# A change to a kernel

A Trainium2 kernel in raw Bass. Each change is traced through the code before it is run; then its result is given, and at the end why.

## The inputs

From the reference program:

~~~python
kernel_name = 'mk_macaron_d2_jaxref_r8_7f5ae3'
~~~

The reference program's inputs, by name, type and shape:

~~~text
L0_attn_x: float32 [16, 256, 128]
L0_attn_Wsq: float32 [128, 128]
L0_attn_bsq: float32 [128]
L0_attn_Wsk: float32 [128, 128]
L0_attn_bsk: float32 [128]
L0_attn_Wsv: float32 [128, 128]
L0_attn_bsv: float32 [128]
L0_attn_Wg: float32 [16, 128]
L0_attn_bg: float32 [16]
L0_attn_Wq: float32 [128, 128]
L0_attn_bq: float32 [128]
L0_attn_Wk: float32 [128, 128]
L0_attn_bk: float32 [128]
L0_attn_Wv: float32 [128, 128]
L0_attn_bv: float32 [128]
L0_attn_Wo: float32 [128, 128]
L0_attn_bo: float32 [128]
L0_attn_temp: float32 [1, 16, 1, 1]
L0_ffn_W: float32 [128, 128]
L0_ffn_b: float32 [128]
L0_ffn_lora_down: float32 [4, 100]
L0_ffn_lora_up: float32 [50, 4]
L0_ffn_down_aux: float32 [100, 128]
L0_ffn_up_aux: float32 [128, 50]
L1_attn_Wq: float32 [128, 128]
L1_attn_Wk: float32 [128, 128]
L1_attn_Wv: float32 [128, 128]
L1_attn_Wg1: float32 [128, 16]
L1_attn_Wg2: float32 [16, 128]
L1_attn_bg2: float32 [128]
L1_attn_Wg: float32 [128, 128]
L1_attn_g_norm_w: float32 [8]
L1_attn_Wo: float32 [128, 128]
L1_ffn_w_q: float32 [128, 512]
L1_ffn_w_k: float32 [128, 512]
L1_ffn_w_gate: float32 [128, 64]
L1_ffn_value_experts: float32 [8, 8, 128, 64]
L1_ffn_output_experts: float32 [8, 8, 64, 128]
~~~

## The kernel

This version passes the check below. Parts that the changes do not touch are left out, as marked.

~~~python
from contextlib import ExitStack
import numpy as np
import concourse.bass as bass
from concourse import mybir
# ... lines 5 to 10 stand in the diff
P = 128
B, T, C = 16, 256, 128
TILES = T // P
LN_EPS = 1e-5
H, D = 16, 8
GLA_RANK = 16
# ... lines 17 to 22 stand in the diff
BLOCKS = 3
MASKED = -1e30
# ... lines 25 to 30 stand in the diff
class Chain:
    def __init__(self, eng, sem):
        self.eng, self.sem, self.base, self.n = eng, sem, 0, 0
    def link(self, ins, static=False):
        self.n += 1
        ins.then_inc(self.sem, 1)
        self.eng.wait_ge(self.sem, self.base + self.n)
        if static is not False:
            self.eng.memset(static[:], 0.0)
    def start(self, base):
        self.base, self.n = base, 0
def of(i, n=1, per=1):
    return (i + 1) * per + n
def before(i, n=1, per=1):
    return i * per + n
def credit(eng, sem, per=1):
    for _ in range(per):
        eng.nop().then_inc(sem, 1)
def ln_stats(dve, chain, s, x_tiles, tiles):
    for t in range(tiles):
        ins = dve.bn_stats(s.stats[:, t, :], x_tiles(t))
    chain.link(ins, static=s.scratch)
    for t in range(tiles):
        ins = dve.bn_aggr(s.mean_var[:, t, :], s.stats[:, t, :])
    chain.link(ins)
    dve.tensor_scalar(s.var_eps[:, 0:tiles], s.mean_var[:, 0:tiles, 1], LN_EPS, None,
                      ALU.add).then_inc(s.var_ready, 1)
def ln_apply(dve, s, x_tiles, tiles, n):
    wait(dve, s.rstd_ready, n + 1)
    wait(dve, s.norm_used, n)
    for t in range(tiles):
        ins = dve.tensor_scalar(s.norm[:, t, :], x_tiles(t), s.mean_var[:, t, 0:1], s.rstd[:, t:t + 1],
                                ALU.subtract, ALU.mult)
    ins.then_inc(s.norm_ready, 1)
def ln_power(pool, s, tiles, n):
    wait(pool, s.var_ready, n + 1)
# ... lines 67 to 72 stand in the diff
    s.var_eps = c.sb("var_eps", [P, tiles])
    s.rstd = c.sb("rstd", [P, tiles])
    s.norm = c.sb("norm", [P, tiles, C])
    s.scratch = c.sb("scratch", [P, 1])
    s.var_ready, s.rstd_ready, s.norm_ready, s.norm_used = c.sems(
# ... lines 78 to 80 left out
class Ctx:
# ... lines 82 to 88 left out
    def sb(self, name, shape, dt=F32):
        return self.stack.enter_context(self.nc.sbuf_tensor(f"{self.phase}_{name}", shape, dt))
    def sem(self, name):
        kept = self.k.sems.setdefault(self.kind, {})
# ... lines 93 to 95 left out
    def sems(self, *names):
        return [self.sem(name) for name in names]
def forget(pool, k, kind):
    for sem in k.sems[kind].values():
        pool.sem_clear(sem)
def phase_load(nc, k, dram):
    with Ctx(nc, k, "load") as c, nc.Block() as block:
# ... lines 103 to 118 left out
        t3 = c.sb("t3", [P, H])
# ... lines 120 to 129 left out
        def _(pool):
            pool.memset(k.minus_half[:], -0.5)
# ... lines 132 to 138 stand in the diff
            pe.wait_ge(loaded, 16 * (len(names) + 1))
            pe.wait_ge(made, 1)
# ... lines 141 to 150 left out
        def _(dve):
# ... lines 152 to 155 left out
            for t in range(TILES):
                dve.tensor_copy(k.bqk_rows[:, t, :], k.bank[3][:, 0:2 * C])
# ... lines 158 to 162 left out
            chain.link(dve.tensor_tensor(k.w_ffn[:], k.bank[2][:, 0:C], w["ffn_WT"][:], ALU.add))
            dve.tensor_scalar(k.w_ffn[:], k.w_ffn[:], 0.5, None, ALU.mult)
            dve.tensor_scalar(k.b_ffn[:], w["ffn_b"][:], 0.5, None, ALU.mult)
            dve.tensor_scalar(k.minus_bg[:], w["gla_bg"][:], -1.0, None, ALU.mult)
            dve.wait_ge(act_step, 4)
# ... lines 168 to 175 stand in the diff
        def _(act):
            act.wait_ge(temp_rows, 1)
# ... lines 178 to 180 left out
            act.activation(t2[:], t2[:], ACT.Exp, scale=-1.0).then_inc(act_step, 1)
            act.wait_ge(act_step, 3)
            act.activation(t2[:], t2[:], ACT.Ln, bias=1.0).then_inc(act_step, 1)
def phase_ffn(nc, k, name, kind="ffn"):
    steps = B * TILES // FFN_TILES
    with Ctx(nc, k, name, kind) as c, nc.Block() as block:
        s = Stage()
        s.minus_half = k.minus_half
        ln_buffers(s, c, FFN_TILES)
        nT = c.sb("nT", [P, FFN_TILES, P])
        nT_ready, y_ready, x_done = (c.sem(n) for n in ("nT_ready", "y_ready", "x_done"))
        dve_step = c.sem("dve_step")
        turned, y = k.bank[0], k.bank[1]
# ... lines 194 to 196 left out
        def _(dve):
# ... lines 198 to 201 left out
            with dve.Fori(0, steps) as i:
# ... lines 203 to 207 left out
                dve.tensor_tensor(x_now, x_now, y[:, :], ALU.add).then_inc(x_done, 1)
# ... lines 209 to 214 left out
        def _(pe):
            credit(pe, y_ready)
            with pe.Fori(0, steps) as i:
# ... lines 218 to 224 left out
                pe.wait_ge(x_done, before(i))
# ... lines 226 to 231 left out
        def _(act):
            credit(act, nT_ready)
            with act.Fori(0, steps) as i:
                act.wait_ge(s.norm_used, i + 1)
                act.wait_ge(y_ready, before(i))
                act.activation(nT[:].rearrange("p a c -> p (a c)"), turned[:, :], ACT.Copy).then_inc(nT_ready, 1)
def outer_and_scan(dve, s, v_banks, v_bias, n):
    dve.wait_ge(s.qkT_ready, of(n))
    dve.wait_ge(s.prod_ready, before(n, 2, 2))
    for chunk in range(D // 2):
        dve.wait_ge(s.v_ready, of(n, chunk + 1, D // 2))
        for e in (2 * chunk, 2 * chunk + 1):
# ... lines 244 to 248 left out
            ins.then_inc(s.kv_done, 1)
        if chunk == 0:
            dve.wait_ge(s.decay_ready, of(n))
        for e in (2 * chunk, 2 * chunk + 1):
            dve.wait_ge(s.kv_done, of(n, e + 1, D))
            dve.tensor_tensor_scan(s.M[:, e, :], s.decay[:], s.kv[:, e, :], 0.0, ALU.mult, ALU.add) \
               .then_inc(s.scan_done, 1)
def query_states(pool, s, n):
    half = D // 2
    pool.wait_ge(s.sum_ready, before(n))
    for j in range(2):
        pool.wait_ge(s.scan_done, of(n, half * (j + 1), D))
        e = slice(half * j, half * (j + 1))
        pool.tensor_tensor(s.prod[:, e, :], s.M[:, e, :], s.qT[:].unsqueeze(1).broadcast_to([P, half, T]),
                           ALU.mult).then_inc(s.prod_ready, 1)
def spread_values(pe, s, v_banks, w_v, n, banks_free):
    for chunk in range(D // 2):
        if chunk < 2:
            banks_free(chunk)
        else:
            pe.wait_ge(s.kv_done, of(n, 2 * (chunk - 1), D))
# ... lines 270 to 273 left out
def recurrence_buffers(s, c):
# ... lines 275 to 284 left out
    s.nT_ready, s.qkz_ready, s.qkT_ready, s.z_read, s.z_parts = c.sems(
        "nT_ready", "qkz_ready", "qkT_ready", "z_read", "z_parts")
    s.softplus_ready, s.decay_ready, s.v_ready, s.kv_done, s.scan_done = c.sems(
        "softplus_ready", "decay_ready", "v_ready", "kv_done", "scan_done")
    s.prod_ready, s.sum_ready, s.act_step, s.dve_step = c.sems(
        "prod_ready", "sum_ready", "act_step", "dve_step")
# ... lines 291 to 294 left out
def phase_mixer(nc, k, name, kind="mixer"):
    w = k.w
    with Ctx(nc, k, name, kind) as c, nc.Block() as block:
        s = Stage()
        s.minus_half = k.minus_half
# ... lines 300 to 332 stand in the diff
                pe.wait_ge(s.nT_ready, before(n))
                for t in range(TILES):
                    ins = pe.transpose(misc[:, t * P:(t + 1) * P], s.norm[:, t, :], w["ident"][:])
                ins.then_inc(s.norm_used, 1)
                pe.wait_ge(s.nT_ready, of(n))
                pe.wait_ge(s.qk_sb, before(n))
                pe.matmul(proj[:, 0:T], w["mix_q"][:], s.nT[:], start=True, stop=True)
                pe.matmul(proj[:, T:2 * T], w["mix_k"][:], s.nT[:], start=True, stop=True)
# ... lines 341 to 351 stand in the diff
                pe.wait_ge(s.hT_ready, of(n))
                for t in range(TILES):
# ... lines 354 to 369 stand in the diff
                    pe.wait_ge(s.kp_ready, of(i))
                if h == 2:
# ... lines 372 to 393 stand in the diff
                    ins = pe.transpose(misc[:, T + t * P:T + (t + 1) * P], s.on[:, t, :], w["ident"][:])
                ins.then_inc(s.on_turned, 1)
            def output(i):
                pe.wait_ge(s.onT_ready, of(i))
                for t in range(TILES):
                    out = o_bank[:, t * C:(t + 1) * C]
# ... lines 400 to 406 stand in the diff
                project(i + 1)
# ... lines 408 to 415 stand in the diff
                turn_qk(i + 1)
# ... lines 417 to 427 stand in the diff
                act.activation(s.kT[:], proj[:, T:2 * T], ACT.Identity, bias=w["mix_bk"][:])
                act.activation(s.qT[:], proj[:, 0:T], ACT.Identity, bias=w["mix_bq"][:]).then_inc(s.qkT_ready, 1)
                act.activation(s.z_relu[:], score_bank[2][:, 0:T], ACT.Relu, bias=w["mix_bg"][:])
                act.activation(s.z_exp[:], score_bank[2][:, 0:T], ACT.Abs, bias=w["mix_bg"][:]).then_inc(s.z_read, 1)
                act.wait_ge(s.z_read, of(n))
                chain.link(act.activation(s.z_exp[:], s.z_exp[:], ACT.Exp, scale=-1.0))
                act.activation(s.z_exp[:], s.z_exp[:], ACT.Ln, bias=1.0).then_inc(s.z_parts, 1)
                act.wait_ge(s.softplus_ready, of(n))
                act.activation(s.decay[:], s.softplus[:], ACT.Exp, scale=-1.0).then_inc(s.decay_ready, 1)
            def h_copy(n):
                act.wait_ge(s.sum_ready, of(n))
                act.activation(s.hT[:], v_banks[1][:, 0:T], ACT.Copy).then_inc(s.hT_ready, 1)
# ... lines 440 to 492 stand in the diff
                ln_stats(dve, chain, s, x_tile(k, n), TILES)
# ... lines 494 to 524 stand in the diff
            qk_rows(0)
# ... lines 526 to 532 stand in the diff
                qk_rows(i + 1)
# ... lines 534 to 540 stand in the diff
    SEL = TILES * NE
    SPREADS = PAIRS * NE // 2
    with Ctx(nc, k, name, kind) as c, nc.Block() as block:
        s = Stage()
        s.minus_half = k.minus_half
# ... lines 546 to 558 left out
        s.parts = c.sb("parts", [P, TILES, PARTS * EH])
        s.partsT = c.sb("partsT", [PARTS * EH, T], BF16)
        s.onehotT = c.sb("onehotT", [EH * NE, T], BF16)
        s.probs = c.sb("probs", [P, EH, CAUSAL])
        s.coef = c.sb("coef", [P, TILES * EH])
        s.o = c.sb("o", [P, TILES * EH, EK])
        s.oT = c.sb("oT", [P, PAIRS, T])
        s.picked = c.sb("picked", [P, 3, 2, T])
        s.taken = c.sb("taken", [P, SEL])
        s.nT_ready, s.q_psum, s.q_ready, s.k_psum, s.k_ready = c.sems(
            "nT_ready", "q_psum", "q_ready", "k_psum", "k_ready")
        s.logits_psum, s.gate_exp_ready, s.onehot_ready, s.rows_ready, s.max_done = c.sems(
            "logits_psum", "gate_exp_ready", "onehot_ready", "rows_ready", "max_done")
        s.parts_ready, s.small_turned, s.small_ready, s.experts_ready, s.selected = c.sems(
            "parts_ready", "small_turned", "small_ready", "experts_ready", "selected")
        s.gated, s.scores_ready, s.exp_done, s.o_psum, s.o_ready = c.sems(
            "gated", "scores_ready", "exp_done", "o_psum", "o_ready")
        s.o_turned, s.oT_ready, s.spread_ready, s.picked_ready, s.picked_used = c.sems(
            "o_turned", "oT_ready", "spread_ready", "picked_ready", "picked_used")
        s.x_done, s.dve_step = c.sems(
            "x_done", "dve_step")
        two, experts, misc, o_banks = k.bank[0:2], k.bank[2:4], k.bank[4], k.bank[5:8]
# ... lines 581 to 584 left out
        def o_group(b):
            first, count = b * OBANK, min(OBANK, results - b * OBANK)
            return first, count, o_banks[b][:, 0:count * (EK + 1)].rearrange("p (r e) -> p r e", e=EK + 1)
        @block.tensor
        def _(pe):
            for sem, per in ((s.q_psum, 2), (s.k_psum, 2), (s.logits_psum, 1), (s.rows_ready, EH), (s.small_turned, 1),
                             (s.experts_ready, SEL), (s.scores_ready, EH), (s.o_psum, 1), (s.o_turned, 1),
                             (s.spread_ready, SPREADS), (s.picked_used, SPREADS)):
                credit(pe, sem, per)
# ... lines 594 to 630 left out
            def scores(i, h):
                if h == 0:
                    pe.wait_ge(s.small_ready, of(i))
                if h >= 2:
                    pe.wait_ge(s.exp_done, of(i, h - 1, EH))
# ... lines 636 to 659 left out
            def weigh(i):
                pe.wait_ge(s.gated, of(i, 2, 2))
                pe.wait_ge(s.exp_done, of(i, EH, EH))
                pe.wait_ge(s.x_done, before(i))
                for h in range(EH):
                    value = [k.values[:, t, h, :] for t in range(TILES)]
                    pe.matmul(o_of(h, EK + 1), s.probs[:, h, 0:P], value[0], start=True, stop=True)
                    pe.matmul(o_of(EH + h, EK + 1), s.probs[:, h, P:2 * P], value[0], start=True, stop=False)
                    ins = pe.matmul(o_of(EH + h, EK + 1), s.probs[:, h, 2 * P:3 * P], value[1], start=False, stop=True)
                ins.then_inc(s.o_psum, 1)
            def turn_o(i):
                pe.wait_ge(s.o_ready, of(i))
                pe.wait_ge(s.k_ready, of(i + 1, 2, 2))
                for p in range(PAIRS):
                    for t in range(TILES):
                        at = (p % 2) * T + t * P
# ... lines 676 to 719 left out
        def _(act):
# ... lines 721 to 726 left out
            def projected(n, psum, dst, ready, scale):
                for b in range(2):
                    act.wait_ge(psum, of(n, b + 1, 2))
                    act.activation(dst[:, 2 * b:2 * b + 2, :].rearrange("p g t -> p (g t)"), experts[b][:, :], ACT.Copy,
                                   scale=scale).then_inc(ready, 1)
            def front(n):
# ... lines 733 to 736 left out
                act.activation(s.gates[:].rearrange("p r e -> p (r e)"), misc[:, T:T + TILES * EH * NE], ACT.Exp,
                               scale=-1.0).then_inc(s.gate_exp_ready, 1)
            front(0)
            with act.Fori(0, B) as i:
# ... lines 741 to 750 left out
                ins.then_inc(s.oT_ready, 1)
        @block.gpsimd
        def _(pool):
            credit(pool, s.gated, TILES)
            ln_power(pool, s, TILES, 0)
            with pool.Fori(0, B) as i:
                ln_power(pool, s, TILES, i + 1)
                for t in range(TILES):
                    pool.wait_ge(s.selected, of(i, NE * (t + 1), SEL))
                    pool.tensor_tensor(k.values[:, t, :, 0:EK], k.values[:, t, :, 0:EK],
                                       s.top_gate[:, t * EH:(t + 1) * EH].unsqueeze(2).broadcast_to([P, EH, EK]),
                                       ALU.mult).then_inc(s.gated, 1)
        @block.vector
        def _(dve):
            for sem, per in ((s.max_done, EH), (s.parts_ready, 1), (s.selected, SEL), (s.o_ready, 1), (s.picked_ready, SPREADS),
                             (s.x_done, 1), (s.onehot_ready, 1)):
                credit(dve, sem, per)
# ... lines 768 to 771 left out
            def route(n):
                wide = [P, TILES * EH, NE]
                dve.wait_ge(s.gate_exp_ready, of(n))
# ... lines 775 to 780 left out
                dve.tensor_tensor(s.onehot[:].rearrange("p t h e -> p (t h) e"), w["rank"][:],
                                  s.best[:].unsqueeze(2).broadcast_to(wide), ALU.is_equal).then_inc(s.onehot_ready, 1)
# ... lines 783 to 793 left out
            first = chain.n
            with dve.Fori(0, B) as i:
# ... lines 796 to 808 left out
                dve.tensor_copy(s.parts[:, :, (PARTS - 1) * EH:PARTS * EH], s.shift[:]).then_inc(s.parts_ready, 1)
# ... lines 810 to 824 left out
                dve.wait_ge(s.oT_ready, of(i))
                for g in range(SPREADS):
                    dve.wait_ge(s.spread_ready, of(i, g + 1, SPREADS))
                    dve.wait_ge(s.picked_used, of(i, g - 2, SPREADS))
                    dve.tensor_tensor(s.picked[:, g % 3], two[g % 2][:, :].rearrange("p (j t) -> p j t", t=T),
                                      s.oT[:, g // (NE // 2), :].unsqueeze(1).broadcast_to([P, 2, T]), ALU.mult).then_inc(s.picked_ready, 1)
# ... lines 831 to 834 left out
                ins.then_inc(s.x_done, 1)
                assert chain.n == 16, chain.n
def phase_gla(nc, k, name, kind="gla"):
    w = k.w
    with Ctx(nc, k, name, kind) as c, nc.Block() as block:
        s = Stage()
        s.minus_half = k.minus_half
        ln_buffers(s, c, TILES)
        recurrence_buffers(s, c)
        s.low = c.sb("low", [GLA_RANK, T])
        s.gate_exp = c.sb("gate_exp", [P, TILES * C])
# ... lines 846 to 859 stand in the diff
        o_heads = o_bank[:, 0:TILES * C].rearrange("p (t e h) -> p t h e", t=TILES, e=D)
        @block.tensor
        def _(pe):
            for sem, per in ((s.v_ready, D // 2), (s.sum_ready, 1), (s.qkz_ready, 1), (s.low_psum, 1),
                             (s.gate_psum, 1), (s.on_turned, 1), (s.out_ready, 1)):
                credit(pe, sem, per)
            def project(n):
# ... lines 867 to 877 left out
                pe.wait_ge(s.low_ready, of(n))
                pe.matmul(z_bank[:, T:2 * T], w["gla_g2"][:], s.low[:], start=True, stop=True).then_inc(s.qkz_ready, 1)
                spread_values(pe, s, v_banks, w["gla_v"], n,
                              lambda chunk: pe.wait_ge(s.kv_done, before(n, D // 2 + 2 * (chunk + 1), D)))
                pe.wait_ge(s.gate_ready, before(n))
# ... lines 883 to 885 left out
            def sum_states(n):
                pe.wait_ge(s.prod_ready, of(n, 2, 2))
                pe.wait_ge(s.on_ready, before(n))
                for t in range(TILES):
                    for e in range(D):
                        at = t * C + e * H
                        ins = pe.matmul(o_bank[:, at:at + H], s.prod[:, e, t * P:(t + 1) * P], w["sum_dh"][:], start=True, stop=True)
                ins.then_inc(s.sum_ready, 1)
            def output(i):
                pe.wait_ge(s.gated_ready, of(i))
                for t in range(TILES):
                    ins = pe.transpose(misc[:, T + t * P:T + (t + 1) * P], s.gated[:, t, :], w["ident"][:])
                ins.then_inc(s.on_turned, 1)
                pe.wait_ge(s.onT_ready, of(i))
                pe.wait_ge(s.x_done, before(i))
                for t in range(TILES):
                    ins = pe.matmul(out_bank[:, t * C:(t + 1) * C], s.onT[:, t * P:(t + 1) * P], w["gla_o"][:], start=True, stop=True)
                ins.then_inc(s.out_ready, 1)
            project(0)
            sum_states(0)
            with pe.Fori(0, B) as i:
                project(i + 1)
                output(i)
                sum_states(i + 1)
# ... lines 910 to 920 stand in the diff
                act.activation(s.low[:], z_bank[0:GLA_RANK, 0:T], ACT.Copy).then_inc(s.low_ready, 1)
                act.wait_ge(s.qkz_ready, of(n))
                act.activation(s.kT[:], proj[:, T:2 * T], ACT.Copy)
                act.activation(s.qT[:], proj[:, 0:T], ACT.Copy).then_inc(s.qkT_ready, 1)
                act.activation(s.z_relu[:], z_bank[:, T:2 * T], ACT.Relu, bias=k.minus_bg[:], scale=-1.0)
                act.activation(s.z_exp[:], z_bank[:, T:2 * T], ACT.Abs, bias=w["gla_bg"][:]).then_inc(s.z_read, 1)
                act.wait_ge(s.z_read, of(n))
                chain.link(act.activation(s.z_exp[:], s.z_exp[:], ACT.Exp, scale=-1.0))
                act.activation(s.z_exp[:], s.z_exp[:], ACT.Ln, bias=1.0).then_inc(s.z_parts, 1)
                act.wait_ge(s.softplus_ready, of(n))
                act.activation(s.decay[:], s.softplus[:], ACT.Exp, scale=-1.0 / GLA_NORM).then_inc(s.decay_ready, 1)
                act.wait_ge(s.gate_psum, of(n))
                act.activation(s.gate_exp[:], gate_bank[:, 0:TILES * C], ACT.Exp, scale=-1.0).then_inc(s.gate_exp_ready, 1)
            def square(n):
                act.wait_ge(s.sum_ready, of(n))
# ... lines 936 to 950 stand in the diff
                pool.tensor_tensor(s.softplus[:], s.z_relu[:], s.z_exp[:], ALU.add).then_inc(s.softplus_ready, 1)
            ln_power(pool, s, TILES, 0)
            softplus(0)
# ... lines 954 to 961 stand in the diff
                softplus(i + 1)
                query_states(pool, s, i + 1)
# ... lines 964 to 992 stand in the diff
                ins.then_inc(s.on_ready, 1)
                outer_and_scan(dve, s, v_banks, None, i + 1)
# ... lines 995 to 1001 stand in the diff
        @block.sync
        def _(sp):
            sp.dma_start(out.rearrange("b (t p) c -> p (b t) c", p=P), k.x[:, 0:B * TILES, :]).then_inc(stored, 16)
            sp.wait_ge(stored, 16)
def build(nc, dram, out):
    k = Stage()
    k.sems, k.stack = {}, ExitStack()
    with k.stack, Ctx(nc, k, "all") as c:
        k.bank = [c.stack.enter_context(nc.psum_tensor(f"bank{i}", [P, 512], F32)) for i in range(8)]
        k.x = c.sb("x", [P, B * TILES + FFN_TILES, C])
        k.w = {n: c.sb("w_" + n, list(a.shape), a.dtype) for n, a in dram.items() if n != "x"}
        k.minus_half = c.sb("minus_half", [P, 64])
        k.ones_row = c.sb("ones_row", [1, P])
        k.w_ffn = c.sb("w_ffn", [P, C])
        k.b_ffn = c.sb("b_ffn", [1, C])
# ... lines 1017 to 1027 stand in the diff
        phase_mixer(nc, k, "mixer")
        phase_ffn(nc, k, "ffn_b")
        phase_moe(nc, k, "moe_a")
# ... lines 1031 to 1035 left out
        return np.repeat(w.reshape(C, H, D).transpose(0, 2, 1), D, axis=2)
# ... lines 1037 to 1091 left out
~~~

## The check

Each version is built for the chip and then run in the instruction-level simulator with its race detector on. The run must end, and the outputs must be finite and agree with the reference within bounds. A version can fail by a data race, a semaphore race, a deadlock, NaN or inf, wrong values, a read of memory that it has not written, or a refusal by the build. The simulator fills memory that was never written with NaN and refuses most reads of bytes that still belong to an earlier tile. The race detector takes semaphore waits and drains, with what follows from them, as order. Queue order serves between TensorE's matmuls and transposes, except in the row-tile case below; on another engine it does not order a compute instruction's write after an earlier compute instruction's read, whatever the distance. It also counts as data races, when nothing orders them, two engines on one PSUM bank and 32-partition quadrant, reads included; two matmuls from different row tiles of one tiling mode into one bank and quadrant; and two Pool instructions in which different Q7 cores both read or both write the same 16 partitions, the cores being counted from each operand's start partition. A wait on an engine's compute instruction covers its earlier compute instructions. Most reads of SBUF or PSUM bytes last written under another tensor's name are refused, padding included.

## Change 1, to the kernel above

~~~diff
--- before.py
+++ after.py
@@ -5,6 +5,7 @@
 ALU = mybir.AluOpType
 ACT = mybir.ActivationFunctionType
 F32 = mybir.dt.float32
+F32R = mybir.dt.float32r
 BF16 = mybir.dt.bfloat16
 U32 = mybir.dt.uint32
 AX_X = mybir.AxisListType.X
@@ -17,6 +18,10 @@
 GLA_NORM = 16.0
 RMS_EPS = 1e-5
 L2_FLOOR = 1e-24
+ROOT_SCALE = 2.0 ** 18
+LANES = P // 32
+GROUPS = H // LANES
+SPLIT = 4
 EXP_SAFE = 80.0
 EH, EK, NE = 8, 64, 8
 PAIRS = EH // 2
@@ -25,6 +30,7 @@
 PARTS = 3
 OBANK = 6
 FFN_TILES = 4
+LOG_EXP_SET = "natural_log_exp_and_others"
 def wait(eng, sem, value):
     if not (isinstance(value, int) and value <= 0):
         eng.wait_ge(sem, value)
@@ -67,6 +73,15 @@
     wait(pool, s.norm_ready, n)
     pool.tensor_tensor(s.rstd[:, 0:tiles], s.var_eps[:, 0:tiles], s.minus_half[:, 0:tiles],
                        ALU.pow).then_inc(s.rstd_ready, 1)
+def root_guess(act, chain, s, z, n):
+    act.wait_ge(s.z_ready, of(n))
+    chain.link(act.activation(s.guess[:], z[:], ACT.Ln))
+    act.activation(s.guess[:], s.guess[:], ACT.Exp, scale=-0.5).then_inc(s.guess_ready, 1)
+def refine_root(dve, chain, s, z, n):
+    dve.wait_ge(s.guess_ready, of(n))
+    chain.link(dve.tensor_tensor(s.rs[:], s.guess[:], z[:], ALU.mult))
+    chain.link(dve.scalar_tensor_tensor(s.rs[:], s.rs[:], -0.5, s.guess[:], ALU.mult, ALU.mult))
+    return dve.scalar_tensor_tensor(s.rs[:], s.rs[:], 1.5, s.guess[:], ALU.add, ALU.mult)
 def ln_buffers(s, c, tiles):
     s.stats = c.sb("stats", [P, tiles, 6])
     s.mean_var = c.sb("mean_var", [P, tiles, 2])
@@ -132,7 +147,6 @@
             pool.memset(k.x[:, B * TILES:, :], 0.0)
             pool.memset(k.vaug[:], 1.0)
             pool.memset(k.values[:], 1.0)
-            pool.memset(k.qk_pad[:], 0.0)
             pool.memset(k.ones_row[:], 1.0).then_inc(made, 1)
         @block.tensor
         def _(pe):
@@ -168,8 +182,8 @@
             chain.link(dve.tensor_tensor(t3[:], t2[:], t1[:], ALU.add))
             dve.tensor_scalar(k.exp_shift[:], t3[:], EXP_SAFE, 0.0, ALU.subtract, ALU.max)
             for t in range(TILES):
-                dve.memset(k.l2_scale[:, t, H:2 * H], 1.0)
-                ins = dve.tensor_copy(k.l2_scale[:, t, 0:H], t3[:])
+                dve.memset(k.l2_scale[:, 1, t, :], ROOT_SCALE ** 0.5)
+                ins = dve.tensor_scalar(k.l2_scale[:, 0, t, :], t3[:], ROOT_SCALE ** 0.5, None, ALU.mult)
             chain.link(ins)
             chain.link(dve.tensor_scalar(k.exp_shift[:], k.exp_shift[:], -1.0, None, ALU.mult))
         @block.scalar
@@ -300,33 +314,36 @@
         ln_buffers(s, c, TILES)
         recurrence_buffers(s, c)
         s.hT = c.sb("hT", [P, T])
-        s.qk = c.sb("qk", [P, TILES, 2 * H, D])
-        s.qk_sq = c.sb("qk_sq", [P, TILES, 2 * H, D])
-        s.ss = c.sb("ss", [P, TILES * 2 * H])
-        s.rs = c.sb("rs", [P, TILES * 2 * H])
-        s.qp = c.sb("qp", [P, H // 4, T])
-        s.kp = c.sb("kp", [P, H // 4, T])
-        s.probs = c.sb("probs", [P, 3, 2 * T])
+        s.qk = c.sb("qk", [P, 2, TILES, C])
+        s.qk_sq = c.sb("qk_sq", [P, 2, TILES, C])
+        s.ss = c.sb("ss", [P, 2 * TILES * H])
+        s.guess = c.sb("guess", [P, 2 * TILES * H])
+        s.rs = c.sb("rs", [P, 2 * TILES * H])
+        s.parts = c.sb("parts", [P, 2, TILES * H, SPLIT, D], F32R)
+        s.qp = c.sb("qp", [P, GROUPS, T], F32R)
+        s.kp = c.sb("kp", [P, GROUPS, T], F32R)
+        s.probs = c.sb("probs", [P, 2 * LANES, 2 * T])
+        s.oT = c.sb("oT", [P, GROUPS, T])
         s.rden = c.sb("rden", [P, TILES, H, 1])
         s.on = c.sb("on", [P, TILES, C])
         s.onT = c.sb("onT", [P, T])
         s.hT_ready, s.qk_rows, s.v_rows, s.qk_sb, s.qk_sq_ready = c.sems(
             "hT_ready", "qk_rows", "v_rows", "qk_sb", "qk_sq_ready")
-        s.ss_ready, s.rs_ready, s.vaug_ready, s.qk_pad_ready, s.q_turned = c.sems(
-            "ss_ready", "rs_ready", "vaug_ready", "qk_pad_ready", "q_turned")
+        s.z_ready, s.guess_ready, s.vaug_ready, s.parts_ready, s.q_turned = c.sems(
+            "z_ready", "guess_ready", "vaug_ready", "parts_ready", "q_turned")
         s.k_turned, s.qp_ready, s.kp_ready, s.scores_ready, s.exp_done = c.sems(
             "k_turned", "qp_ready", "kp_ready", "scores_ready", "exp_done")
         s.pv_done, s.on_ready, s.on_turned, s.onT_ready, s.out_ready = c.sems(
             "pv_done", "on_ready", "on_turned", "onT_ready", "out_ready")
-        s.x_done, s.pool_step = c.sems(
-            "x_done", "pool_step")
+        s.x_done, s.normed, s.oT_ready, s.o_rows, s.q_high = c.sems(
+            "x_done", "normed", "oT_ready", "o_rows", "q_high")
         score_bank, o_bank, misc, proj, v_banks = k.bank[0:3], k.bank[3], k.bank[4], k.bank[5], k.bank[6:8]
-        o_view = o_bank[:, 0:TILES * H * (D + 1)].rearrange("p (t h e) -> p t h e", t=TILES, h=H)
+        o_rows = [score_bank[t][:, :].rearrange("p (h e) -> p h e", h=H) for t in range(TILES)]
         @block.tensor
         def _(pe):
             for sem, per in ((s.v_ready, D // 2), (s.sum_ready, 1), (s.qkz_ready, 1), (s.qk_rows, 1), (s.v_rows, 1),
-                             (s.q_turned, 1), (s.k_turned, 1), (s.scores_ready, H), (s.pv_done, H),
-                             (s.on_turned, 1), (s.out_ready, 1)):
+                             (s.q_turned, 1), (s.k_turned, 1), (s.scores_ready, H), (s.pv_done, GROUPS),
+                             (s.o_rows, 1), (s.on_turned, 1), (s.out_ready, 1)):
                 credit(pe, sem, per)
             def project(n):
                 pe.wait_ge(s.norm_ready, n + 1)
@@ -341,11 +358,12 @@
                 pe.matmul(score_bank[2][:, 0:T], w["mix_g"][:], s.nT[:], start=True, stop=True).then_inc(s.qkz_ready, 1)
                 spread_values(pe, s, v_banks, w["mix_v"], n,
                               lambda chunk: pe.wait_ge(s.kp_ready, before(n)))
-            def rows(n):
+            def sum_states(n):
                 pe.wait_ge(s.prod_ready, of(n, 2, 2))
                 for e in range(D):
                     ins = pe.matmul(v_banks[1][:, 0:T], w["sum_d"][:, e, :], s.prod[:, e, :], start=(e == 0), stop=(e == D - 1))
                 ins.then_inc(s.sum_ready, 1)
+            def rows(n):
                 for t in range(TILES):
                     ins = pe.matmul(v_banks[0][:, t * C:(t + 1) * C], s.nT[:, t * P:(t + 1) * P], w["v"][:], start=True, stop=True)
                 ins.then_inc(s.v_rows, 1)
@@ -354,16 +372,18 @@
                     ins = pe.matmul(proj[:, t * 2 * C:(t + 1) * 2 * C], s.hT[:, t * P:(t + 1) * P], w["qk"][:], start=True, stop=True)
                 ins.then_inc(s.qk_rows, 1)
             def turn_qk(n):
-                pe.wait_ge(s.qk_pad_ready, of(n))
+                pe.wait_ge(s.parts_ready, of(n))
                 pe.wait_ge(s.vaug_ready, of(n))
-                for banks, first, turned in ((score_bank, 0, s.q_turned), (v_banks, H, s.k_turned)):
-                    for g in range(H // 4):
+                for banks, which, turned in ((score_bank, 0, s.q_turned), (v_banks, 1, s.k_turned)):
+                    for g in range(GROUPS):
                         for t in range(TILES):
-                            at = (g % 2) * T + t * P
+                            at, first = (g % 2) * T + t * P, t * H + LANES * g
                             ins = pe.transpose(banks[g // 2][:, at:at + P],
-                                               k.qk_pad[:, t, first + 4 * g:first + 4 * g + 4, :].rearrange("p h e -> p (h e)"),
+                                               s.parts[:, which, first:first + LANES].rearrange("p h s e -> p (h s e)").bitcast(F32),
                                                w["ident"][:])
                     ins.then_inc(turned, 1)
+            def lane(j):
+                return slice(32 * j, 32 * (j + 1))
             def scores(i, h):
                 if h == 0:
                     pe.wait_ge(s.qp_ready, of(i))
@@ -372,22 +392,30 @@
                     pe.wait_ge(s.z_read, of(i + 1))
                 if h >= 3:
                     pe.wait_ge(s.exp_done, of(i, h - 2, H))
-                lane = slice(32 * (h % 4), 32 * (h % 4) + D)
                 for kt in range(TILES):
-                    ins = pe.matmul(score_bank[h % 3][:, kt * T:(kt + 1) * T], s.kp[lane, h // 4, kt * P:(kt + 1) * P],
-                                    s.qp[lane, h // 4, :], start=True, stop=True)
+                    ins = pe.matmul(score_bank[h % 3][:, kt * T:(kt + 1) * T], s.kp[lane(h % LANES), h // LANES, kt * P:(kt + 1) * P],
+                                    s.qp[lane(h % LANES), h // LANES, :], start=True, stop=True)
                 ins.then_inc(s.scores_ready, 1)
-            def weigh(i, h):
-                if h == 0:
+            def weigh(i, g):
+                if g == 0:
                     pe.wait_ge(s.x_done, before(i))
                     pe.wait_ge(s.vaug_ready, of(i))
-                pe.wait_ge(s.exp_done, of(i, h + 1, H))
-                for qt in range(TILES):
-                    for kt in range(TILES):
-                        at = kt * T + qt * P
-                        ins = pe.matmul(o_view[:, qt, h, :], s.probs[:, h % 3, at:at + P], k.vaug[:, kt, h, :],
+                if g >= 2:
+                    pe.wait_ge(s.oT_ready, of(i, g - 1, GROUPS))
+                pe.wait_ge(s.exp_done, of(i, LANES * (g + 1), H))
+                for kt in range(TILES):
+                    for j in range(LANES):
+                        h = LANES * g + j
+                        ins = pe.matmul(o_bank[lane(j), (g % 2) * T:(g % 2 + 1) * T], k.vaug[:, kt, h, :],
+                                        s.probs[:, h % (2 * LANES), kt * T:(kt + 1) * T],
                                         start=(kt == 0), stop=(kt == TILES - 1))
                 ins.then_inc(s.pv_done, 1)
+            def turn_back(i):
+                pe.wait_ge(s.oT_ready, of(i, GROUPS, GROUPS))
+                for t in range(TILES):
+                    for g in range(GROUPS):
+                        ins = pe.transpose(score_bank[t][:, g * P:(g + 1) * P], s.oT[:, g, t * P:(t + 1) * P], w["ident"][:])
+                ins.then_inc(s.o_rows, 1)
             def turn_o(i):
                 pe.wait_ge(s.on_ready, of(i))
                 for t in range(TILES):
@@ -400,7 +428,9 @@
                     pe.matmul(out, s.onT[:, t * P:(t + 1) * P], w["o"][:], start=True, stop=False)
                     ins = pe.matmul(out, k.ones_row[:], w["bo"][:], start=False, stop=True)
                 ins.then_inc(s.out_ready, 1)
+            lag = LANES + 1
             project(0)
+            sum_states(0)
             rows(0)
             turn_qk(0)
             with pe.Fori(0, B) as i:
@@ -408,8 +438,10 @@
                 for h in range(H + 2):
                     if h < H:
                         scores(i, h)
-                    if h >= 2:
-                        weigh(i, h - 2)
+                    if h >= lag and (h - lag) % LANES == 0:
+                        weigh(i, (h - lag) // LANES)
+                sum_states(i + 1)
+                turn_back(i)
                 rows(i + 1)
                 turn_o(i)
                 output(i)
@@ -417,11 +449,13 @@
         @block.scalar
         def _(act):
             for sem, per in ((s.nT_ready, 1), (s.qkT_ready, 1), (s.z_read, 1), (s.z_parts, 1), (s.decay_ready, 1),
-                             (s.exp_done, H), (s.hT_ready, 1), (s.onT_ready, 1), (s.qk_sq_ready, 1), (s.qp_ready, 1)):
+                             (s.exp_done, H), (s.hT_ready, 1), (s.onT_ready, 1), (s.qk_sq_ready, 1), (s.qp_ready, 1),
+                             (s.guess_ready, 1), (s.oT_ready, GROUPS), (s.q_high, 1)):
                 credit(act, sem, per)
+            nc.scalar.preload_act_table_set(LOG_EXP_SET)
             chain = Chain(act, s.act_step)
             def project(n):
-                chain.start(n)
+                chain.start(2 * n)
                 act.wait_ge(s.norm_used, n + 1)
                 act.activation(s.nT[:], misc[:, 0:T], ACT.Copy).then_inc(s.nT_ready, 1)
                 act.wait_ge(s.qkz_ready, of(n))
@@ -440,53 +474,61 @@
             def square(n):
                 act.wait_ge(s.qk_sb, of(n))
                 act.activation(s.qk_sq[:], s.qk[:], ACT.Square).then_inc(s.qk_sq_ready, 1)
+            def q_high(n):
+                act.wait_ge(s.normed, of(n))
+                act.activation(s.parts[:, 0, :, 0:2, :], s.qk[:, 0].rearrange("p t (h e) -> p (t h) e", e=D).unsqueeze(2)
+                               .broadcast_to([P, TILES * H, 2, D]), ACT.Copy).then_inc(s.q_high, 1)
             def q_copy(n):
                 act.wait_ge(s.q_turned, of(n))
                 for b in range(2):
                     ins = act.activation(s.qp[:, 2 * b:2 * b + 2, :].rearrange("p g t -> p (g t)"), score_bank[b][:, :], ACT.Copy)
                 ins.then_inc(s.qp_ready, 1)
+            def o_copy(i, g):
+                act.wait_ge(s.pv_done, of(i, g + 1, GROUPS))
+                act.activation(s.oT[:, g, :], o_bank[:, (g % 2) * T:(g % 2 + 1) * T], ACT.Copy).then_inc(s.oT_ready, 1)
             project(0)
             h_copy(0)
             square(0)
+            root_guess(act, chain, s, s.ss, 0)
+            q_high(0)
             q_copy(0)
             with act.Fori(0, B) as i:
                 project(i + 1)
                 for h in range(H):
                     act.wait_ge(s.scores_ready, of(i, h + 1, H))
-                    act.wait_ge(s.pv_done, of(i, h - 2, H))
-                    act.activation(s.probs[:, h % 3, :], score_bank[h % 3][:, :], ACT.Exp,
+                    if h % LANES == 0:
+                        act.wait_ge(s.pv_done, of(i, h // LANES - 1, GROUPS))
+                    act.activation(s.probs[:, h % (2 * LANES), :], score_bank[h % 3][:, :], ACT.Exp,
                                    bias=k.exp_shift[:, h:h + 1]).then_inc(s.exp_done, 1)
+                    if h % LANES == LANES - 1 and h > LANES:
+                        o_copy(i, h // LANES - 1)
+                o_copy(i, GROUPS - 1)
                 h_copy(i + 1)
+                square(i + 1)
                 act.wait_ge(s.on_turned, of(i))
                 act.activation(s.onT[:], misc[:, T:2 * T], ACT.Copy).then_inc(s.onT_ready, 1)
-                square(i + 1)
+                root_guess(act, chain, s, s.ss, i + 1)
+                q_high(i + 1)
                 q_copy(i + 1)
         @block.gpsimd
         def _(pool):
             forget(pool, k, "ffn")
-            for sem, per in ((s.softplus_ready, 1), (s.prod_ready, 2), (s.rs_ready, 1)):
+            for sem, per in ((s.softplus_ready, 1), (s.prod_ready, 2)):
                 credit(pool, sem, per)
             def front(n):
                 pool.wait_ge(s.z_parts, of(n))
                 pool.tensor_tensor(s.softplus[:], s.z_relu[:], s.z_exp[:], ALU.add).then_inc(s.softplus_ready, 1)
                 query_states(pool, s, n)
-            def norms(n):
-                pool.wait_ge(s.ss_ready, of(n))
-                pool.tensor_tensor(s.rs[:], s.ss[:], s.minus_half[:, 0:TILES * 2 * H], ALU.pow).then_inc(s.pool_step, 1)
-                pool.wait_ge(s.pool_step, n + 1)
-                pool.tensor_tensor(s.rs[:], s.rs[:], k.l2_scale[:].rearrange("p t h -> p (t h)"), ALU.mult).then_inc(s.rs_ready, 1)
             ln_power(pool, s, TILES, 0)
             front(0)
             ln_power(pool, s, TILES, 1)
-            norms(0)
             with pool.Fori(0, B) as i:
                 front(i + 1)
                 ln_power(pool, s, TILES, i + 2)
-                norms(i + 1)
         @block.vector
         def _(dve):
-            for sem, per in ((s.kv_done, D), (s.scan_done, D), (s.qk_sb, 1), (s.vaug_ready, 1), (s.ss_ready, 1),
-                             (s.qk_pad_ready, 1), (s.kp_ready, 1), (s.on_ready, 1), (s.x_done, 1)):
+            for sem, per in ((s.kv_done, D), (s.scan_done, D), (s.qk_sb, 1), (s.vaug_ready, 1), (s.z_ready, 1),
+                             (s.normed, 1), (s.parts_ready, 1), (s.kp_ready, 1), (s.on_ready, 1), (s.x_done, 1)):
                 credit(dve, sem, per)
             chain = Chain(dve, s.dve_step)
             def norm_rows(n):
@@ -494,31 +536,43 @@
                 ln_apply(dve, s, x_tile(k, n), TILES, n)
             def qk_rows(n):
                 dve.wait_ge(s.qk_rows, of(n))
-                dve.tensor_tensor(s.qk[:].rearrange("p t h e -> p (t h e)"), proj[:, :],
-                                  k.bqk_rows[:].rearrange("p t c -> p (t c)"), ALU.add).then_inc(s.qk_sb, 1)
+                dve.tensor_tensor(s.qk[:].rearrange("p w t c -> p t w c"), proj[:, :].rearrange("p (t w c) -> p t w c", w=2, c=C),
+                                  k.bqk_rows[:].rearrange("p t (w c) -> p t w c", w=2), ALU.add).then_inc(s.qk_sb, 1)
                 dve.wait_ge(s.v_rows, of(n))
                 dve.tensor_tensor(k.vaug[:, :, :, 0:D].rearrange("p t h e -> p (t h) e"),
                                   v_banks[0][:, 0:TILES * C].rearrange("p (g e) -> p g e", e=D),
                                   k.bv_rows[:].rearrange("p t (h e) -> p (t h) e", e=D), ALU.add).then_inc(s.vaug_ready, 1)
+                heads = s.qk[:].rearrange("p w t (h e) -> p (w t h) e", e=D)
                 dve.wait_ge(s.qk_sq_ready, of(n))
-                chain.link(dve.tensor_reduce(s.ss[:], s.qk_sq[:].rearrange("p t h e -> p (t h) e"), AX_X, ALU.add))
-                dve.tensor_scalar(s.ss[:], s.ss[:], L2_FLOOR, None, ALU.max).then_inc(s.ss_ready, 1)
-                dve.wait_ge(s.rs_ready, of(n))
-                dve.tensor_tensor(k.qk_pad[:, :, :, 0:D].rearrange("p t h e -> p (t h) e"),
-                                  s.qk[:].rearrange("p t h e -> p (t h) e"),
-                                  s.rs[:].unsqueeze(2).broadcast_to([P, TILES * 2 * H, D]), ALU.mult).then_inc(s.qk_pad_ready, 1)
+                chain.link(dve.tensor_reduce(s.ss[:], s.qk_sq[:].rearrange("p w t (h e) -> p (w t h) e", e=D), AX_X, ALU.add))
+                dve.tensor_scalar(s.ss[:], s.ss[:], L2_FLOOR, ROOT_SCALE, ALU.max, ALU.mult).then_inc(s.z_ready, 1)
+                chain.link(refine_root(dve, chain, s, s.ss, n))
+                chain.link(dve.tensor_tensor(s.rs[:], s.rs[:], k.l2_scale[:].rearrange("p w t h -> p (w t h)"), ALU.mult))
+                dve.tensor_tensor(heads, heads, s.rs[:].unsqueeze(2).broadcast_to([P, 2 * TILES * H, D]),
+                                  ALU.mult).then_inc(s.normed, 1)
+                half = [P, TILES * H, 2, D]
+                q, kk = [s.qk[:, which].rearrange("p t (h e) -> p (t h) e", e=D).unsqueeze(2).broadcast_to(half)
+                         for which in range(2)]
+                dve.wait_ge(s.normed, of(n))
+                chain.link(dve.tensor_copy(s.parts[:, 1, :, 0:SPLIT:2, :], kk))
+                dve.tensor_tensor(s.parts[:, 1, :, 1:SPLIT:2, :], kk, s.parts[:, 1, :, 0:SPLIT:2, :].bitcast(F32), ALU.subtract)
+                dve.wait_ge(s.q_high, of(n))
+                dve.tensor_tensor(s.parts[:, 0, :, 2:SPLIT, :], q, s.parts[:, 0, :, 0:2, :].bitcast(F32),
+                                  ALU.subtract).then_inc(s.parts_ready, 1)
             def k_copy(n):
                 dve.wait_ge(s.k_turned, of(n))
                 for b in range(2):
                     ins = dve.tensor_copy(s.kp[:, 2 * b:2 * b + 2, :].rearrange("p g t -> p (g t)"), v_banks[b][:, :])
                 ins.then_inc(s.kp_ready, 1)
             def weighted(i):
-                dve.wait_ge(s.pv_done, of(i, H, H))
-                chain.link(dve.reciprocal(s.rden[:], o_view[:, :, :, D:D + 1]))
-                dve.tensor_tensor(s.on[:].rearrange("p t (h e) -> p (t h) e", e=D),
-                                  o_view[:, :, :, 0:D].rearrange("p t h e -> p (t h) e"),
-                                  s.rden[:].rearrange("p t h e -> p (t h) e").broadcast_to([P, TILES * H, D]),
-                                  ALU.mult).then_inc(s.on_ready, 1)
+                dve.wait_ge(s.o_rows, of(i))
+                for t in range(TILES):
+                    ins = dve.reciprocal(s.rden[:, t], o_rows[t][:, :, D:D + 1])
+                chain.link(ins)
+                for t in range(TILES):
+                    ins = dve.tensor_tensor(s.on[:, t, :].rearrange("p (h e) -> p h e", e=D), o_rows[t][:, :, 0:D],
+                                            s.rden[:, t].broadcast_to([P, H, D]), ALU.mult)
+                ins.then_inc(s.on_ready, 1)
             norm_rows(0)
             outer_and_scan(dve, s, v_banks, w["mix_bv"], 0)
             norm_rows(1)
@@ -526,7 +580,7 @@
             k_copy(0)
             first = chain.n
             with dve.Fori(0, B) as i:
-                chain.start(4 * i + first)
+                chain.start(9 * i + first)
                 outer_and_scan(dve, s, v_banks, w["mix_bv"], i + 1)
                 norm_rows(i + 2)
                 weighted(i)
@@ -534,7 +588,7 @@
                 dve.wait_ge(s.out_ready, of(i))
                 dve.tensor_tensor(x_seq(k, i), x_seq(k, i), o_bank[:, 0:TILES * C], ALU.add).then_inc(s.x_done, 1)
                 k_copy(i + 1)
-                assert chain.n == 4
+                assert chain.n == 9, chain.n
 def phase_moe(nc, k, name, kind="moe"):
     w = k.w
     CAUSAL = BLOCKS * P
@@ -846,14 +900,15 @@
         s.gate = c.sb("gate", [P, TILES * C])
         s.o_sq = c.sb("o_sq", [P, TILES, D, H])
         s.ms = c.sb("ms", [P, TILES * H])
+        s.guess = c.sb("guess", [P, TILES * H])
         s.rs = c.sb("rs", [P, TILES * H])
         s.on = c.sb("on", [P, TILES, C])
         s.gated = c.sb("gated", [P, TILES, C])
         s.onT = c.sb("onT", [P, T])
         s.low_psum, s.low_ready, s.gate_psum, s.gate_exp_ready, s.gate_ready = c.sems(
             "low_psum", "low_ready", "gate_psum", "gate_exp_ready", "gate_ready")
-        s.o_sq_ready, s.ms_ready, s.rs_ready, s.on_ready, s.gated_ready = c.sems(
-            "o_sq_ready", "ms_ready", "rs_ready", "on_ready", "gated_ready")
+        s.o_sq_ready, s.z_ready, s.guess_ready, s.on_ready, s.gated_ready = c.sems(
+            "o_sq_ready", "z_ready", "guess_ready", "on_ready", "gated_ready")
         s.on_turned, s.onT_ready, s.out_ready, s.x_done = c.sems(
             "on_turned", "onT_ready", "out_ready", "x_done")
         o_bank, out_bank, gate_bank, z_bank, misc, proj, v_banks = *k.bank[0:6], k.bank[6:8]
@@ -910,11 +965,13 @@
         @block.scalar
         def _(act):
             for sem, per in ((s.nT_ready, 1), (s.qkT_ready, 1), (s.z_read, 1), (s.z_parts, 1), (s.decay_ready, 1),
-                             (s.low_ready, 1), (s.gate_exp_ready, 1), (s.o_sq_ready, 1), (s.onT_ready, 1)):
+                             (s.low_ready, 1), (s.gate_exp_ready, 1), (s.o_sq_ready, 1), (s.onT_ready, 1),
+                             (s.guess_ready, 1)):
                 credit(act, sem, per)
+            nc.scalar.preload_act_table_set(LOG_EXP_SET)
             chain = Chain(act, s.act_step)
             def project(n):
-                chain.start(n)
+                chain.start(2 * n)
                 act.wait_ge(s.norm_used, n + 1)
                 act.activation(s.nT[:], misc[:, 0:T], ACT.Copy).then_inc(s.nT_ready, 1)
                 act.wait_ge(s.low_psum, of(n))
@@ -936,15 +993,17 @@
                 act.activation(s.o_sq[:].rearrange("p t e h -> p (t e h)"), o_bank[:, 0:TILES * C], ACT.Square).then_inc(s.o_sq_ready, 1)
             project(0)
             square(0)
+            root_guess(act, chain, s, s.ms, 0)
             with act.Fori(0, B) as i:
                 project(i + 1)
                 act.wait_ge(s.on_turned, of(i))
                 act.activation(s.onT[:], misc[:, T:2 * T], ACT.Copy).then_inc(s.onT_ready, 1)
                 square(i + 1)
+                root_guess(act, chain, s, s.ms, i + 1)
         @block.gpsimd
         def _(pool):
             forget(pool, k, "moe")
-            for sem, per in ((s.softplus_ready, 1), (s.prod_ready, 2), (s.rs_ready, 1), (s.gated_ready, 1)):
+            for sem, per in ((s.softplus_ready, 1), (s.prod_ready, 2), (s.gated_ready, 1)):
                 credit(pool, sem, per)
             def softplus(n):
                 pool.wait_ge(s.z_parts, of(n))
@@ -954,8 +1013,6 @@
             query_states(pool, s, 0)
             ln_power(pool, s, TILES, 1)
             with pool.Fori(0, B) as i:
-                pool.wait_ge(s.ms_ready, of(i))
-                pool.tensor_tensor(s.rs[:], s.ms[:], s.minus_half[:, 0:TILES * H], ALU.pow).then_inc(s.rs_ready, 1)
                 pool.wait_ge(s.on_ready, of(i))
                 pool.tensor_tensor(s.gated[:].rearrange("p t c -> p (t c)"), s.on[:].rearrange("p t c -> p (t c)"), s.gate[:],
                                    ALU.mult).then_inc(s.gated_ready, 1)
@@ -964,29 +1021,31 @@
                 ln_power(pool, s, TILES, i + 2)
         @block.vector
         def _(dve):
-            for sem, per in ((s.kv_done, D), (s.scan_done, D), (s.gate_ready, 1), (s.ms_ready, 1), (s.on_ready, 1),
+            for sem, per in ((s.kv_done, D), (s.scan_done, D), (s.gate_ready, 1), (s.z_ready, 1), (s.on_ready, 1),
                              (s.x_done, 1)):
                 credit(dve, sem, per)
             chain = Chain(dve, s.dve_step)
             def norm_rows(n):
                 ln_stats(dve, chain, s, x_tile(k, n), TILES)
                 ln_apply(dve, s, x_tile(k, n), TILES, n)
+            def mean_square(n):
+                dve.wait_ge(s.o_sq_ready, of(n))
+                chain.link(dve.tensor_reduce(s.ms[:].rearrange("p (t h) -> p t h", h=H),
+                                             s.o_sq[:].rearrange("p t e h -> p t h e"), AX_X, ALU.add))
+                dve.tensor_scalar(s.ms[:], s.ms[:], 1.0 / D, RMS_EPS, ALU.mult, ALU.add).then_inc(s.z_ready, 1)
             norm_rows(0)
             outer_and_scan(dve, s, v_banks, None, 0)
             norm_rows(1)
+            mean_square(0)
             first = chain.n
             with dve.Fori(0, B) as i:
-                chain.start(6 * i + first)
-                dve.wait_ge(s.o_sq_ready, of(i))
-                chain.link(dve.tensor_reduce(s.ms[:].rearrange("p (t h) -> p t h", h=H),
-                                             s.o_sq[:].rearrange("p t e h -> p t h e"), AX_X, ALU.add))
-                dve.tensor_scalar(s.ms[:], s.ms[:], 1.0 / D, RMS_EPS, ALU.mult, ALU.add).then_inc(s.ms_ready, 1)
+                chain.start(9 * i + first)
                 dve.wait_ge(s.gate_exp_ready, of(i))
                 chain.link(dve.tensor_scalar(s.gate[:], s.gate_exp[:], 1.0, None, ALU.add))
                 chain.link(dve.reciprocal(s.gate[:], s.gate[:]))
                 chain.link(dve.tensor_tensor(s.gate[:], gate_bank[:, 0:TILES * C], s.gate[:], ALU.mult))
                 dve.tensor_tensor(s.gate[:], s.gate[:], k.gnorm_rows[:].rearrange("p t c -> p (t c)"), ALU.mult).then_inc(s.gate_ready, 1)
-                dve.wait_ge(s.rs_ready, of(i))
+                chain.link(refine_root(dve, chain, s, s.ms, i))
                 for t in range(TILES):
                     ins = dve.tensor_tensor(s.on[:, t, :].rearrange("p (h e) -> p h e", e=D), o_heads[:, t],
                                             s.rs[:, t * H:(t + 1) * H].unsqueeze(2).broadcast_to([P, H, D]), ALU.mult)
@@ -995,7 +1054,8 @@
                 norm_rows(i + 2)
                 dve.wait_ge(s.out_ready, of(i))
                 dve.tensor_tensor(x_seq(k, i), x_seq(k, i), out_bank[:, 0:TILES * C], ALU.add).then_inc(s.x_done, 1)
-                assert chain.n == 6
+                mean_square(i + 1)
+                assert chain.n == 9, chain.n
 def phase_store(nc, k, out):
     with Ctx(nc, k, "store") as c, nc.Block() as block:
         stored = c.sem("stored")
@@ -1017,11 +1077,10 @@
         k.bqk_rows = c.sb("bqk_rows", [P, TILES, 2 * C])
         k.bv_rows = c.sb("bv_rows", [P, TILES, C])
         k.gnorm_rows = c.sb("gnorm_rows", [P, TILES, C])
-        k.l2_scale = c.sb("l2_scale", [P, TILES, 2 * H])
+        k.l2_scale = c.sb("l2_scale", [P, 2, TILES, H])
         k.exp_shift = c.sb("exp_shift", [P, H])
         k.minus_bg = c.sb("minus_bg", [P, 1])
-        k.vaug = c.sb("vaug", [P, TILES, H, D + 1])
-        k.qk_pad = c.sb("qk_pad", [P, TILES, 2 * H, 32])
+        k.vaug = c.sb("vaug", [P, TILES, H, 32])
         k.values = c.sb("values", [P, TILES, EH, EK + 1])
         phase_load(nc, k, dram)
         phase_ffn(nc, k, "ffn_a")
~~~

### Trace

1. The diff, hunk by hunk.
   - Constants: `F32R`, `ROOT_SCALE`, `LANES` = 4, `GROUPS` = 4, `SPLIT` = 4, `LOG_EXP_SET`.
   - `root_guess` (ScalarE Ln, Exp) and `refine_root` (VectorE); buffers `guess`, `rs`; semaphores `z_ready`, `guess_ready`.
   - Load: the `qk_pad` memset goes; `l2_scale` is laid out [P, 2, TILES, H].
   - Mixer buffers: `qk`, `qk_sq`, `parts` (F32R), `qp`/`kp` (F32R), `probs` with 8 slots, `oT`; `o_rows` views score banks 0 and 1.
   - Mixer TensorE: `sum_states` split from `rows`; `turn_qk` reads `parts`; `weigh` by group into `o_bank` quadrants; `turn_back`; `lag` = 5.
   - Mixer ScalarE: `q_high`, `o_copy`, chain base 2n, new exp waits. Pool loses `norms`. VectorE does the norm and split, and `weighted` reads `o_rows`.
   - GLA: root on ScalarE and VectorE, `mean_square` moved to the loop's end.
   - Build: `vaug` last dim 32, `qk_pad` gone.

2. Chain counts. Mixer VectorE per trip: `ln_stats` 2, `weighted` 1, and `qk_rows` with reduce 1, `refine_root` 2 inside plus 1 around it, `l2_scale` 1, `tensor_copy` 1. That is 2+1+6 = 9, and `chain.start(9 * i + first)` and the assert say 9. Mixer ScalarE: one link in `project`, one in `root_guess`; `chain.start(2 * n)` agrees. GLA VectorE: gate 3, refine 3, norm 2, mean square 1, again 9. The counts agree.

3. GLA hand-over. Does `mean_square(i+1)` overwrite `ms` while ScalarE's Ln still reads it? `refine_root` in trip i waits `guess_ready` of(i), which follows the Ln, and `mean_square(i+1)` comes later on VectorE behind chain links. Does `square(i+1)` overwrite `o_sq` under the reduce of i? It waits `sum_ready` of(i+1); TensorE's `sum_states(i+1)` waits `on_ready` for i, and VectorE posts that after the reduce. `guess` is rewritten only after `z_ready` of(i+1), posted after refine i. Closed.

4. Mixer root and split. `z` is `ss` floored and scaled in `L2_FLOOR, ROOT_SCALE, ALU.max, ALU.mult`, at least 2.6e-19, so Ln is finite. The refinement gives -0.5·g²z, then (that + 1.5)·g, one Newton step; here the sign is right. `l2_scale` carries ROOT_SCALE^0.5, cancelling the scale. ScalarE's `q_high` waits `normed`; VectorE's q residual waits `q_high`; the k residual reads the copy linked just before it. `q` parts are high, high, low, low and `k` parts high, low, high, low, so the 32-row product holds all four terms. `parts` of n+1 is written after `normed` of n+1, and VectorE reaches that after `k_copy(n)`, which waits `k_turned` of n. Closed.

5. `scores`. The stationary operand is `s.kp[lane, g, 128]`, the moving one `s.qp[lane, g, 256]`, both F32R from dim 0 start 32j. Different row tiles use `score_bank[h % 3]` for h and h+3. Before scores(h), `exp_done` of(i, h-2) covers the exp of h-3, so those matmuls are separated through ScalarE. Closed.

6. `weigh(i, g)`. Output `o_bank[lane(j), (g % 2) * T:(g % 2 + 1) * T]` is partitions 32j to 32j+31 and 256 columns: bank 3, quadrant j. `k.vaug[:, kt, h, :]` is [128, 32] and was set to 1.0 everywhere in load before its value columns are written, so columns 9 to 31 are defined. Start flags: the kt = 0 matmul of quadrant j clears only that bank and quadrant, and the next write there is kt = 1 of the same head. The Trainium skill's PSUM page puts the zero region at bank × quadrant, so the interleaving over j does no harm. The earlier group's data in the other half keeps its values, since only bits are cleared.

7. Who reads bank 3, and when? ScalarE's `o_copy` reads `o_bank[:, (g % 2) * T:(g % 2 + 1) * T]`, all four quadrants of the same bank. Are weigh(g+1) and o_copy(g) ordered?
   - TensorE: with lag 5, weigh(0) is issued at h = 5, weigh(1) at 9, weigh(2) at 13, weigh(3) at 17.
   - ScalarE: `if h % LANES == LANES - 1 and h > LANES` puts o_copy(0) after exp 7, o_copy(1) after exp 11, o_copy(2) after exp 15, o_copy(3) after the loop.

8. Trip i, g = 1. weigh(1) waits `exp_done` of(i, 8): exp 7 is finished. `if g >= 2` is false, so there is no `oT_ready` wait. scores(9), just ahead of it, waits only `exp_done` of(i, 7). So nothing TensorE has waited for lies after exp 7. o_copy(0) is the next ScalarE instruction after exp 7; it waits `pv_done` of(i, 1), which weigh(0) alone provides. So weigh(1) writes columns 256 to 511 of bank 3 and o_copy(0) reads columns 0 to 255 of bank 3, both released by about the same event, with no wait between them in either direction.

9. Can another wait order the pair? `oT_ready` of(i, 1) is first waited by weigh(2). scores(10) and scores(11) wait exp 8 and exp 9, which are after o_copy(0), but they are issued behind weigh(1). On ScalarE the first later wait on `pv_done` that covers weigh(1) is exp 12's of(i, 2) or o_copy(1), both behind o_copy(0). No edge exists.

10. The same shape recurs. weigh(2) waits `oT_ready` of(i, 1), so o_copy(0), and exp 11; o_copy(1) follows exp 11 and is unordered with weigh(2). weigh(3) and o_copy(2) likewise. The columns differ, but the Trainium skill's PSUM page says a different address in one bank and quadrant still collides, TensorE write against ScalarE read included, and the check counts it as a data race. The halves are a double buffer inside one bank, which guards the bytes and not the bank.

11. Deadlock over these waits? exp 8 needs `pv_done` 1, from weigh(0) at h = 5, which needs exps 0 to 3. weigh(2) needs o_copy(0), which needs weigh(0). weigh(3) needs o_copy(1), which needs weigh(1). The last o_copy(3) needs weigh(3) at h = 17, within `range(H + 2)`. No cycle.

12. The tail of a trip. `turn_back` waits all four `oT_ready`, so every exp read of score banks 0 and 1 is done. `weighted` waits `o_rows`; `turn_qk(i+1)` overwrites those banks only after `parts_ready` of(i+1), posted after `weighted(i)`. `output(i)` writes `o_bank` after `turn_back`'s wait, and the next weigh(0) waits `x_done`. Those are ordered.

13. Build risk. VectorE and ScalarE write F32R tiles by dtype, and `parts` is read back as F32 by same-size bitcast; PSUM outputs are F32. Views of `o_rows` are 16 × 32 = 512 columns, one bank. `preload_act_table_set` has no printed definition, and the Trainium skill does not say more about it. Space: known mixer growth is roughly 17 KiB, while the total cannot be formed from what is printed. None of this shows a refusal.

14. Weighing. Steps 7 to 10 give a bank conflict that no wait removes, present in every mixer trip whatever the timing, from the first sequence on. Nothing found earlier in the run competes with it. The forecast is a data race on bank 3 between `weigh(i, 1)` and `o_copy(i, 0)`.

Verdict before the run: it fails with a data race (chance of passing: 6 in 100).

### Result

The version failed with a data race.

~~~text
PsumBankConflict: PSUM bank conflict (core 0): PE WRITE(bank3) and the earlier Activation READ(bank3) both use PSUM bank 3, partitions 0-31, and nothing orders them: the earlier instruction is Activation instruction #44 and engine PE is only synchronized with Activation instructions through #43.
Prior Instruction I-788 : ACT Activation wait:S[mixer_pv_done]>=R[Activation_tmp_785] out=[dt.float32@mixer_oT_set:[[1024, 128], [1, 256]]] in=[dt.float32@bank3_set:[[512, 128], [1, 256]], 0, 1, 0] func=ActivationFunctionType.Copy  update:S[mixer_oT_ready]++1
Current Instruction I-536 :  PE Matmult wait:S[mixer_exp_done]>=R[PE_tmp_533] out=[dt.float32@bank3_set+256:[[512, 32], [1, 256]]] in=[dt.float32@mixer_probs_set+2048:[[4096, 128], [1, 256]], dt.float32@all_vaug_set+128:[[1024, 128], [1, 32]]] start_tensor_calc=True stop_tensor_calc=False tile_size=(128, 32) tile_position=(0, 0) 
~~~

## Trying a fix

Step 8 found it: the PE write at `bank3_set+256`, with `probs` +2048 and `vaug` +128 for head 4, is weigh(1); Activation #44 is o_copy(0). A repair must make every weigh after the first await the preceding group's copy; one wait covers steps 8 and 10.

~~~diff
--- before.py
+++ after.py
@@ -401,6 +401,6 @@
                     pe.wait_ge(s.x_done, before(i))
                     pe.wait_ge(s.vaug_ready, of(i))
-                if g >= 2:
-                    pe.wait_ge(s.oT_ready, of(i, g - 1, GROUPS))
+                if g >= 1:
+                    pe.wait_ge(s.oT_ready, of(i, g, GROUPS))
                 pe.wait_ge(s.exp_done, of(i, LANES * (g + 1), H))
                 for kt in range(TILES):
~~~

weigh(g) now starts only after o_copy(g - 1), and o_copy(g) already waits for weigh(g), so both directions on bank 3 are ordered. No cycle arises: o_copy(g - 1) follows exp 4g + 3, whose scores are issued before weigh(g) at h = 4g + 5. The count stays within one trip's four increments and the credit. Remaining risks are a hidden fault in left-out lines, float32r build rules or the accuracy of the new root; these weigh little. Chance of passing: 82 in 100.

The patched version passed the check.

The pass confirms the ordering of bank 3 in the simulator; the patched version was not run on a chip. The patch cures the fault: `of(i, g, GROUPS)` makes each group after the first wait for the preceding group's copy. It rules out overlap of `weigh(i, g)` with `o_copy(i, g - 1)`, which the same quadrants of one bank cannot offer.

The sentence before the run that a repair must make `weigh` wait is too strict. The pair uses different columns, so the other order would serve too: `o_copy(i, g - 1)` could wait for `pv_done` of(i, g + 1, GROUPS), with the old `oT_ready` wait kept. That form was not run.

## Why change 1 failed

The deciding rule, that different addresses in one bank and quadrant collide, comes from the Trainium skill's PSUM page and is the checker's too. On a chip, overlap would raise `PSUM_COLLISION` and mostly give the colliding reader wrong data, by that page; no chip run is shown.

In the earlier kernel, `weighted` read `o_bank` only after `pv_done` of(i, H, H), and the next trip's `weigh` waited `x_done`.

The trace in hindsight. The forecast was right. Steps 7 to 9 decided it, and the message names their pair.

Step 10 is right for g = 2 and 3, by the same waits, though the message names only the first pair.

Step 9 is false in "scores(10) and scores(11) wait exp 8 and exp 9, which are after o_copy(0)": `exp_done` of(i, h - 2, H) makes them wait for exp 7 and exp 8, and exp 7 comes before o_copy(0). Both are issued behind weigh(1), so its conclusion stands.

Step 13 left `preload_act_table_set` and the space total open; this run reached simulation, so the build accepted both. The patched version keeps the float32r tiles, the GLA hand-over and the chain counts, and its pass supports steps 2 to 4 and 11 to 12 in the simulator.

To carry over. When two engines use different columns of one PSUM bank, check that every pair of their accesses that shares a 32-partition quadrant is ordered, the first group without a reuse wait included.
